# Four-layer image network with gated attention, selective scans and depthwise convolutions

A Trainium2 kernel in Tile, and a series of changes to it. Each change is traced through the code, then its result is given.

The kernel runs a gated linear-attention layer, a selective-scan layer fused with a depthwise-convolution layer, and a four-direction selective-scan layer, passing images between them through DRAM tiles. In `scan_run`, ScalarE forms `da` and most of `xbt` (GpSimd forms the last block on odd `n`), TensorE transposes into `xb`, VectorE runs `tensor_tensor_scan`, GpSimd multiplies by `cb`, and TensorE sums the states into `u.y`. Projections, norms, convolutions and preparation of later units are generators that `side.add` gives windows counted in scan steps, so their instructions interleave with the scan's. Slots per tag bound what is in flight, and the framework inserts the waits from the reads and writes in the order in which the code issues them. The depthwise convolutions that call `replicas` load shifted copies of 32 channels into the partitions of `rep` and sum the taps with a block matrix on TensorE.

## The inputs

The reference program's inputs, by name, type and shape:

~~~text
x: float32 [16, 192, 32, 32]
L0_conv_ln_w: float32 [192]
L0_conv_ln_b: float32 [192]
L0_conv_w_up: float32 [192, 768]
L0_conv_b_up: float32 [768]
L0_conv_conv_k: float32 [384, 4]
L0_conv_conv_b: float32 [384]
L0_conv_w_q: float32 [384, 384]
L0_conv_w_k: float32 [384, 384]
L0_conv_w_i: float32 [1152, 12]
L0_conv_b_i: float32 [12]
L0_conv_w_f: float32 [1152, 12]
L0_conv_b_f: float32 [12]
L0_conv_skip: float32 [384]
L0_conv_mh_w: float32 [384]
L0_conv_mh_b: float32 [384]
L0_conv_w_down: float32 [384, 192]
L0_conv_b_down: float32 [192]
L0_conv_w_lin: float32 [192, 192]
L0_conv_b_lin: float32 [192]
L0_conv_conv2_w: float32 [192, 192, 3, 3]
L0_conv_conv2_b: float32 [192]
L0_conv_bn_g: float32 [192]
L0_conv_bn_b: float32 [192]
L1_conv_norm_w: float32 [192]
L1_conv_norm_b: float32 [192]
L1_conv_skip_scale: float32 [1]
L1_conv_in_proj_w: float32 [768, 192]
L1_conv_conv_w: float32 [384, 4]
L1_conv_conv_b: float32 [384]
L1_conv_x_proj_w: float32 [44, 384]
L1_conv_dt_proj_w: float32 [384, 12]
L1_conv_dt_proj_b: float32 [384]
L1_conv_A_log: float32 [384, 16]
L1_conv_D: float32 [384]
L1_conv_out_proj_w: float32 [192, 384]
L1_conv_proj_w: float32 [192, 192]
L1_conv_proj_b: float32 [192]
L2_conv_w: float32 [192, 1, 3, 3]
L2_conv_b: float32 [192]
L2_conv_gamma: float32 [192]
L2_conv_beta: float32 [192]
L3_conv_W_in: float32 [192, 768]
L3_conv_b_in: float32 [768]
L3_conv_conv_w: float32 [384, 1, 4, 4]
L3_conv_conv_b: float32 [384]
L3_conv_x_proj_w: float32 [4, 44, 384]
L3_conv_dt_proj_w: float32 [4, 384, 12]
L3_conv_dt_proj_b: float32 [4, 384]
L3_conv_A_log: float32 [4, 384, 16]
L3_conv_Ds: float32 [4, 384]
L3_conv_ln_g: float32 [384]
L3_conv_ln_b: float32 [384]
L3_conv_W_out: float32 [384, 192]
L3_conv_b_out: float32 [192]
L3_conv_dw_w: float32 [192, 1, 3, 3]
L3_conv_dw_b: float32 [192]
L3_conv_bn_g: float32 [192]
L3_conv_bn_b: float32 [192]
L3_conv_bn_mean: float32 [192]
L3_conv_bn_var: float32 [192]
L3_conv_pw_w: float32 [192, 192]
L3_conv_pw_b: float32 [192]
L3_conv_r_w: float32 [2, 192]
L3_conv_r_b: float32 [2]
~~~

## The kernel

This version passes the check below. Parts that the changes do not touch are left out, as marked.

~~~python
import math
import numpy as np
import concourse.bacc as bacc
import concourse.bass as bass
import concourse.tile as tile
from concourse import mybir
from concourse.bass_utils import run_bass_kernel_spmd
F32 = mybir.dt.float32
AF = mybir.ActivationFunctionType
ALU = mybir.AluOpType
AX = mybir.AxisListType
PSUM = bass.MemoryType.PSUM
DRAM = bass.MemoryType.DRAM
ADD, SUB, MUL, MAX, MIN, POW = ALU.add, ALU.subtract, ALU.mult, ALU.max, ALU.min, ALU.pow
C = 192
HP = 96
DI = 384
S = 1024
W = 32
NH, DH = 12, 32
NS, RK = 16, 12
XD = RK + 2 * NS
U = 512
NCH = U // 128
EPS = 1e-5
LNEXP = "natural_log_exp_and_others"
class Pack:
    def __init__(self, parts):
        self.parts, self.cols, self.at = parts, [], {}
    def add(self, name, a):
        a = np.asarray(a, np.float32)
        self.at[name] = (sum(c.shape[1] for c in self.cols), a.shape[1])
        self.cols.append(a)
    def vec(self, name, v):
        v = np.asarray(v, np.float32)
        v = v.reshape(v.shape[0], -1)
# ... lines 37 to 41 left out
def shape_constants():
# ... lines 43 to 51 left out
    k0.add("mask", np.where(s <= t, 0.0, -1e30))
    bd = np.zeros((128, 4, 33))
    for j in range(4):
        bd[32 * j : 32 * j + 32, j] = 1.0
    k0.add("bd", bd.reshape(128, 132))
    sel = np.zeros((128, 3, 128))
    for h in range(NH):
        sel[h, h // 4, 32 * (h % 4) : 32 * (h % 4) + 32] = 1.0
    k0.add("sel", sel.reshape(128, 384))
    reset = np.ones((128, U))
    reset[:, ::128] = 0.0
    k0.add("reset", reset)
    k.add("eps", np.full((128, 1), EPS))
    k.add("eye", np.tile(np.eye(32), (4, 1)))
    row = np.zeros((128, 1))
    row[[XD, 64 + XD]] = 1.0
    k.add("ones_row", row)
    k.add("one", np.ones((128, 1)))
    k.add("mhalf", np.full((128, 48), -0.5))
    return k, k0
def taps(w):
    c, n, m = w.shape
    return np.asarray(w, np.float32).reshape(c // 32, 32, n, m).transpose(3, 1, 0, 2).reshape(32 * m, -1)
def lay_out(a):
    p96, p128 = Pack(HP), Pack(128)
    for n in ("ln_w", "ln_b", "b_down", "b_lin", "conv2_b", "bn_g", "bn_b"):
        p96.vec("0" + n, a["L0_conv_" + n])
    for n in ("b_up", "conv_k", "conv_b", "skip", "mh_w", "mh_b"):
        p128.vec("0" + n, a["L0_conv_" + n])
    gates = np.zeros((128, 2), np.float32)
    gates[:NH, 0] = a["L0_conv_b_i"]
    gates[:NH, 1] = a["L0_conv_b_f"]
    p128.add("0gates", gates)
    for n in ("norm_w", "norm_b", "proj_b"):
        p96.vec("1" + n, a["L1_conv_" + n])
    p96.add("1skip_scale", np.broadcast_to(a["L1_conv_skip_scale"].reshape(1, 1), (HP, 1)))
    p128.add("1conv_r", taps(a["L1_conv_conv_w"].reshape(DI, 1, 4)))
# ... lines 89 to 149 left out
def halves(n=S, step=512):
    return [slice(i, i + step) for i in range(0, n, step)]
def lag(n):
    for _ in range(n):
        yield
def finish(steps):
    for _ in steps:
        pass
# ... lines 158 to 160 left out
    def add(self, kind, steps, start, end):
        self.tasks.append([kind, steps, start, end, 0])
# ... lines 163 to 188 left out
class Program:
    def __init__(self, tc, ins, out, at):
        self.tc, self.nc, self.ins, self.out = tc, tc.nc, ins, out
        self.at96, self.at128, self.atc, self.atc0 = at
        self.nb = ins["x"].shape[0]
    def v96(self, name, i=0, n=1):
        o = self.at96[name][0]
        return self.p96[:, o + i : o + i + n]
# ... lines 197 to 199 left out
    def k(self, name, parts=128):
        o, n = self.atc[name]
        return self.const[:parts, o : o + n]
# ... lines 203 to 205 left out
    def load(self, pool, name, shape):
        t = pool.tile(shape, F32, name=name)
# ... lines 208 to 215 left out
    def run(self):
        tc, nc = self.tc, self.nc
        with tc.tile_pool(name="const", bufs=1) as cp, tc.tile_pool(name="scratch", bufs=1, space=DRAM) as dp:
# ... lines 219 to 221 left out
            self.y0 = dp.tile([self.nb, HP, 2, S], F32, name="y0")
            self.x2 = dp.tile([self.nb, HP, 2, S], F32, name="x2")
            self.y2 = dp.tile([self.nb, HP, 2, S], F32, name="y2")
            self.x3 = dp.tile([self.nb, HP, 2, S], F32, name="x3d")
            self.x1 = dp.tile([self.nb, HP, 2, S], F32, name="x1d")
            self.xf1 = dp.tile([self.nb, HP, 2, S], F32, name="xf1d")
            self.sz3 = dp.tile([2, 2, 128, 3, 512], F32, name="sz3")
            self.bn0 = cp.tile([HP, 2, 2], F32, name="bn0")
            self.bn2 = cp.tile([HP, 2, 2], F32, name="bn2")
# ... lines 231 to 233 left out
    def batch_norm(self, pool, g, b, into):
        nc = self.nc
        for m in range(2):
            mv = pool.tile([HP, 2], F32, name="bnmv")
            nc.vector.bn_aggr(mv, self.stats[:, m].rearrange("p a b -> p (a b)"))
            r = pool.tile([HP, 1], F32, name="bnr")
# ... lines 240 to 242 left out
            t = pool.tile([HP, 1], F32, name="bnt")
            nc.vector.tensor_tensor(t, mv[:, 0:1], into[:, m, 0:1], MUL)
            nc.vector.tensor_tensor(into[:, m, 1:2], self.v96(b, m), t, SUB)
    def group_norm(self, pool, psum, x):
        nc = self.nc
        st = pool.tile([HP, 2, 2, 6], F32, name="gnst")
        mv = pool.tile([HP, 2, 2], F32, name="gnmv")
# ... lines 250 to 253 left out
        ps = psum.tile([128, 512], F32, name="mm")
        nc.tensor.matmul(ps[:HP, :2], self.k("group", HP), mv[:, :, 0], start=True, stop=True)
        mean = pool.tile([HP, 2], F32, name="gnmean")
        nc.vector.tensor_copy(mean, ps[:HP, :2])
        d = pool.tile([HP, 2], F32, name="gnd")
        nc.vector.tensor_tensor(d, mv[:, :, 0], mean, SUB)
        q = pool.tile([HP, 2], F32, name="gnq")
        nc.vector.tensor_tensor(q, d, d, MUL)
        nc.vector.tensor_tensor(q, q, mv[:, :, 1], ADD)
        ps = psum.tile([128, 512], F32, name="mm")
        nc.tensor.matmul(ps[:HP, :2], self.k("group", HP), q, start=True, stop=True)
        r = pool.tile([HP, 2], F32, name="gnr")
# ... lines 266 to 268 left out
    def layer_norm(self, pool, psum, xs, outs, ones, p, n):
        nc = self.nc
        mean = psum.tile([128, 512], F32, name="mm")
# ... lines 272 to 275 left out
        var = psum.tile([128, 512], F32, name="mm")
        for i, o in enumerate(outs):
            sq = pool.tile([128, 512], F32, name="lnsq", bufs=1)
            nc.scalar.activation(sq[:p, :n], o, AF.Square)
            nc.tensor.matmul(var[:p, :n], ones, sq[:p, :n], start=i == 0, stop=i == len(xs) - 1)
        r = pool.tile([128, 512], F32, name="lnr", bufs=1)
# ... lines 282 to 285 left out
    def bank(self, psum, name="mm"):
        return psum.tile([128, 512], F32, name=name, bufs=1)
    def group_norm_slices(self, pool, psum, x):
        nc = self.nc
        st = pool.tile([HP, 2, 2, 6], F32, name="gnst")
        mv = pool.tile([HP, 2, 2], F32, name="gnmv")
# ... lines 292 to 295 left out
        for m in range(2):
            nc.vector.bn_aggr(mv[:, m], st[:, m].rearrange("p a b -> p (a b)"))
        yield from lag(2)
        ps = self.bank(psum)
        nc.tensor.matmul(ps[:HP, :2], self.k("group", HP), mv[:, :, 0], start=True, stop=True)
        yield
        mean = pool.tile([HP, 2], F32, name="gnmean")
        nc.vector.tensor_copy(mean, ps[:HP, :2])
        d = pool.tile([HP, 2], F32, name="gnd")
        nc.vector.tensor_tensor(d, mv[:, :, 0], mean, SUB)
        q = pool.tile([HP, 2], F32, name="gnq")
# ... lines 307 to 312 left out
        r = pool.tile([HP, 2], F32, name="gnr")
# ... lines 314 to 317 left out
    def layer_norm_slices(self, pool, psum, xs, outs, ones, p, n):
# ... lines 319 to 327 left out
        for i, o in enumerate(outs):
            sq = pool.tile([128, 512], F32, name="lnsq", bufs=1)
# ... lines 330 to 333 left out
        r = pool.tile([128, 512], F32, name="lnr", bufs=1)
# ... lines 335 to 340 left out
    def layer0(self):
        tc = self.tc
        with (
            tc.tile_pool(name="w0", bufs=1) as wp,
            tc.tile_pool(name="s0", bufs=2) as sp,
            tc.tile_pool(name="b0", bufs=2) as bp,
            tc.tile_pool(name="d0", bufs=3, space=DRAM) as dp,
            tc.tile_pool(name="ps0", bufs=2, space=PSUM) as psum,
        ):
            self.layer0_weights(wp, bp, psum)
            self.stats = wp.tile([HP, 2, 2 * self.nb, 6], F32, name="stats")
# ... lines 352 to 372 left out
    def layer0_weights(self, wp, bp, psum):
# ... lines 374 to 382 left out
        self.b_up = wp.tile([128, 6], F32, name="b_up")
        ps = psum.tile([128, 512], F32, name="mm")
# ... lines 385 to 393 left out
        self.w_g = wp.tile([128, 3, 44], F32, name="w_g")
        qt = bp.tile([128, 3, U], F32, name="q")[:, :, :DI]
        kt = bp.tile([128, 3, U], F32, name="k")[:, :, :DI]
        nc.sync.dma_start(qt, self.ins["w0_qt"])
        nc.sync.dma_start(kt, self.ins["w0_kt"])
        for c in range(3):
            ps = psum.tile([128, 512], F32, name="mm")
# ... lines 401 to 408 left out
        for i in range(2):
            v1 = wp.tile([128, NH, DH + 1], F32, name=f"v1{i}")
            nc.vector.memset(v1, 1.0)
            yp = wp.tile([HP, 2, W + 2, W + 2], F32, name=f"ypad{i}")
# ... lines 413 to 415 left out
    def layer0_conv2(self, b, part, bp, psum):
# ... lines 417 to 419 left out
        ps = psum.tile([128, 512], F32, name="conv", bufs=1)
# ... lines 421 to 429 left out
        y = bp.tile([HP, 512], F32, name="y", bufs=1)
# ... lines 431 to 433 left out
    def layer0_front(self, i, sp, bp, dp, psum):
# ... lines 435 to 438 left out
        if first:
            x = self.image[b] = bp.tile([HP, 2, S], F32, name="x", bufs=1)
# ... lines 441 to 448 left out
        xn = bp.tile([HP, 2, U], F32, name="xn", bufs=1)
# ... lines 450 to 454 left out
        xin = bp.tile([128, 3, U + 3], F32, name="xin")
# ... lines 456 to 459 left out
        xact = bp.tile([128, 3, U], F32, name="xact")
        sz = bp.tile([128, 3, U], F32, name="sz")
        for t in range(6):
            ps = psum.tile([128, 512], F32, name="mm")
# ... lines 464 to 479 left out
        xl = bp.tile([HP, 2, U], F32, name="xl")
        for m in range(2):
            ps = psum.tile([128, 512], F32, name="mm")
# ... lines 483 to 495 left out
        for w, name, scale in ((self.w_q, "q", 1.0), (self.w_k, "k", DH**-0.5)):
            o = unit[name] = bp.tile([128, 3, U], F32, name=name)
            for t in range(3):
                ps = psum.tile([128, 512], F32, name="mm")
# ... lines 500 to 520 left out
    def layer0_gates(self, unit, carry, sp, dp, psum):
        nc = self.nc
        ps = psum.tile([128, 512], F32, name="mm")
# ... lines 524 to 528 left out
        u = sp.tile([NH, U], F32, name="ug", bufs=1)
        nc.vector.tensor_scalar(u, ps[:NH], self.v128("0gates", 0)[:NH], None, ADD)
        f = sp.tile([NH, U], F32, name="fg", bufs=1)
        nc.vector.tensor_copy(f, ps[32:44])
        bf = self.v128("0gates", 1)[:NH]
        a = sp.tile([NH, U], F32, name="ag", bufs=1)
# ... lines 535 to 540 left out
        m = sp.tile([NH, U + 1], F32, name="mg", bufs=1)
# ... lines 542 to 546 left out
        unit["m"] = sp.tile([NH, 1], F32, name="mend")
        nc.vector.tensor_copy(unit["m"], m[:, U : U + 1])
        s = sp.tile([NH, U], F32, name="sg", bufs=1)
        nc.vector.tensor_tensor_scan(s, self.k0("reset", NH), f, 0.0, MUL, ADD)
        nc.vector.tensor_tensor(u, u, s, SUB)
        a = sp.tile([NH, U], F32, name="ag", bufs=1)
        nc.vector.tensor_tensor(a, s, m[:, 1:], SUB)
        unit["u"] = u
        unit["row"] = dp.tile([NH, U], F32, name="row")
        nc.sync.dma_start(unit["row"], a)
        yield
        w = unit["w"] = sp.tile([NH, NCH, 128], F32, name="wg", bufs=1)
# ... lines 559 to 564 left out
    def layer0_decays(self, unit, sp, psum):
        nc = self.nc
        ps = psum.tile([128, 512], F32, name="mm")
# ... lines 568 to 578 left out
        uw = unit["uw"] = sp.tile([128, NCH, 2, NH], F32, name="uw")
        nc.vector.tensor_copy(uw, ps[:, :n].rearrange("p (c j h) -> p c j h", c=NCH, j=2))
        dec = unit["dec"] = sp.tile([128, 3, NCH], F32, name="dec")
        nc.vector.tensor_copy(dec, ps[:, n : n + 3 * NCH].rearrange("p (g c) -> p g c", g=3))
    def layer0_weigh(self, k, bp):
        nc = self.nc
        e = k.e = bp.tile([128, NH, 128], F32, name="e")
# ... lines 586 to 589 left out
    def layer0_scores(self, k, bp, psum):
        nc = self.nc
        q, k_, xin = k.unit["q"], k.unit["k"], k.unit["xin"]
        k.s = [psum.tile([128, 3, 128], F32, name="s", bufs=4) for _ in range(4)]
# ... lines 594 to 598 left out
        k.kt = bp.tile([128, DI], F32, name="kt")
        ps = psum.tile([128, 512], F32, name="mm")
# ... lines 601 to 604 left out
        ps = psum.tile([128, 512], F32, name="mm")
# ... lines 606 to 611 left out
    def layer0_step(self, g, n, chunks, sp, bp, psum):
# ... lines 613 to 618 left out
        if k:
            ev = k.e.rearrange("p (i j) t -> p j i t", j=4)
            p = []
            for j in range(4):
                p.append(bp.tile([128, 3, 128], F32, name="p", bufs=3))
                nc.vector.tensor_tensor(p[j], k.s[j], ev[:, j], MUL)
            vr = bp.tile([128, NH, DH + 1], F32, name="vr", bufs=1)
# ... lines 626 to 634 left out
            if g % (S // 128):
                it = psum.tile([128, 512], F32, name="mm")
# ... lines 637 to 641 left out
                h = bp.tile([128, NH, DH + 1], F32, name="h")
# ... lines 643 to 646 left out
            num = psum.tile([128, NH, DH + 1], F32, name="num", bufs=1)
# ... lines 648 to 650 left out
            if it is None:
                h = bp.tile([128, NH, DH + 1], F32, name="h")
# ... lines 653 to 666 left out
    def layer0_state(self, k, vr, last, bp, psum):
        nc = self.nc
        ps = psum.tile([128, 512], F32, name="mm")
# ... lines 670 to 674 left out
        new = k.state = bp.tile([128, 3, 132], F32, name="state")
# ... lines 676 to 684 left out
    def layer0_norm(self, k, h, sp, bp):
        nc = self.nc
        x = h[:, :, :DH]
        mean = sp.tile([128, NH], F32, name="mhm")
        nc.vector.tensor_reduce(mean, x, AX.X, ADD)
        nc.vector.tensor_scalar(mean, mean, 1.0 / DH, None, MUL)
        hs = k.hs = bp.tile([128, NH, DH], F32, name="hs")
        nc.gpsimd.tensor_tensor(hs, x, mean[:, :, None].to_broadcast([128, NH, DH]), SUB)
        sq = bp.tile([128, NH, DH], F32, name="sq", bufs=1)
        nc.scalar.activation(sq, hs, AF.Square)
        d = sp.tile([128, NH], F32, name="den")
        nc.vector.tensor_tensor(d, h[:, :, DH], h[:, :, DH], MUL)
        nc.vector.tensor_scalar(d, d, 1.0, EPS, MAX, MUL)
        var = sp.tile([128, NH], F32, name="mhv")
# ... lines 699 to 703 left out
    def layer0_output(self, k, bp, psum):
        nc = self.nc
        if k.c == 0:
            k.unit["ht"] = bp.tile([128, 3, U], F32, name="ht", bufs=1)
        ht = k.unit["ht"][:, :, k.tok]
        ps = psum.tile([128, 512], F32, name="mm")
# ... lines 710 to 717 left out
    def layer0_down(self, unit, psum):
# ... lines 719 to 722 left out
        for m in range(2):
            ps = psum.tile([128, 512], F32, name="mm")
# ... lines 725 to 733 left out
    def scan_rows(self, seen, w_x, n, bp, dp, psum):
# ... lines 735 to 741 left out
        dbl = bp.tile([m, 512], F32, name="dbl", bufs=n)
        nc.scalar.activation(dbl, ps[:m], AF.Identity, bias=self.k("ones_row", m))
        row = dp.tile([n, NS, 512], F32, name="row", bufs=5)
# ... lines 745 to 751 left out
        bt = bp.tile([128, 4, n, NS], F32, name="bt", bufs=4)
# ... lines 753 to 757 left out
    def scan_prep(self, u, rows, q, xc, xt, new, w_dt, bp, psum):
        nc = self.nc
        ident = self.k("ident")
        dbl, row, bt = rows
        dbl = dbl[64 * q : 64 * q + XD + 1]
        u.row, u.bt = row[q], bt[:, :, q]
        u.dt = bp.tile([128, 3, 512], F32, name="dt")
        for t in range(3):
            ps = self.bank(psum, "mp")
            nc.tensor.matmul(ps, w_dt[:, t * 128 : (t + 1) * 128], dbl, start=True, stop=True)
            yield from lag(2)
            e = bp.tile([128, 512], F32, name="lnsq", bufs=1)
            nc.scalar.activation(e, ps, AF.Abs)
# ... lines 771 to 774 left out
        u.ut = bp.tile([128, 4, DI], F32, name="ut")
        flat, xflat = u.ut.rearrange("p c d -> p (c d)"), xt.rearrange("p c d -> p (c d)")
        blocks = [divmod(i, 3) for i in range(12)]
        if new:
            rows = xc[:, :, 512 * u.half : 512 * u.half + 512]
            for j in range(3):
                ps = self.bank(psum, "mp")
# ... lines 782 to 787 left out
        for j in range(3):
# ... lines 789 to 794 left out
            yield
        u.ready = True
    def scan_run(self, units, side, bp, psum):
        nc = self.nc
        ident = self.k("ident")
        steps = [(u, n) for u in units for n in range(NS)]
        xbt, xb, da, h = {}, {}, {}, {}
        last = []
        def in_order(ins):
            if last:
                self.tc.add_manual_dep(
                    ins.ins, last.pop(), mybir.DependencyInfo(mybir.DependencyClass.NoSync, mybir.DependencyReason.DATA)
                )
            last.append(ins.ins.name)
        def times_b(i):
            if i >= len(steps):
                return
            u, n = steps[i]
            assert u.ready
            t = xbt[i] = bp.tile([128, 4, DI], F32, name="xbt")
            for c in range(4):
                b = u.bt[:, c, n : n + 1]
                if c == 3 and n % 2:
                    nc.gpsimd.tensor_scalar(t[:, c], u.ut[:, c], b, None, MUL)
                else:
                    nc.scalar.activation(t[:, c], u.ut[:, c], AF.Copy, scale=b)
            c_n = u.c[n] = bp.tile([128, 512], F32, name="cb", bufs=4)
            nc.sync.dma_start(c_n, u.row[n : n + 1, :].partition_broadcast(128))
        def decay(i, t):
            if i >= len(steps):
                return
            u, n = steps[i]
            da[i, t] = bp.tile([128, 512], F32, name="da", bufs=5)
            nc.scalar.activation(da[i, t], u.dt[:, t], AF.Exp, scale=u.neg_a(t, n))
        def turn(i, t):
            if i >= len(steps):
                return
            xb[i, t] = psum.tile([128, 512], F32, name="xb", bufs=3)
            for c in range(4):
                in_order(nc.tensor.transpose(
                    xb[i, t][:, c * 128 : (c + 1) * 128], xbt[i][:, c, t * 128 : (t + 1) * 128], ident
                ))
        def scan(i, t):
            u, n = steps[i]
            first = u.carry_in is None
            if t == 0:
                h[i] = bp.tile([128, 3, 512], F32, name="h", bufs=4)
            hv, dv, xv = h[i][:, t], da.pop((i, t)), xb.pop((i, t))
            if u.rev:
                hv, dv, xv = hv[:, ::-1], dv[:, ::-1], xv[:, ::-1]
            nc.vector.tensor_tensor_scan(hv, dv, xv, 0.0 if first else u.carry_in[:, n, t : t + 1], MUL, ADD)
        def times_c(i):
            u, n = steps[i]
            if u.carry_out is not None:
                end = 0 if u.rev else 511
                nc.gpsimd.tensor_copy(u.carry_out[:, n], h[i][:, :, end])
            nc.gpsimd.tensor_tensor(h[i], h[i], u.c.pop(n)[:, None, :].to_broadcast([128, 3, 512]), MUL)
        def total(i, part):
            if i < 0:
                return
            u, n = steps[i]
            if n == 0 and part == 0:
                u.y = psum.tile([128, 12, 128], F32, name="y", bufs=1)
            for j in range(4 * part, 4 * part + 4):
                c, t = divmod(j, 3)
                in_order(nc.tensor.matmul(
                    u.y[:, j], h[i][:, t, c * 128 : (c + 1) * 128], ident, is_transpose=True,
                    start=n == 0 and j % 4 == 0, stop=n == NS - 1, skip_group_check=True,
                ))
            if part == 2:
                h.pop(i)
                if n == NS - 1:
                    u.finish(u.y.rearrange("p a b -> p (a b)"))
# ... lines 868 to 891 left out
    def skip(self, d, x, into):
        self.nc.gpsimd.tensor_tensor(into, x, d[:, None, :].to_broadcast([128, 4, DI]), MUL)
        yield
# ... lines 895 to 899 left out
    def layer12(self):
        tc = self.tc
        with (
            tc.tile_pool(name="w1", bufs=1) as wp,
            tc.tile_pool(name="s1", bufs=2) as sp,
            tc.tile_pool(name="b1", bufs=2) as bp,
            tc.tile_pool(name="d1", bufs=3, space=DRAM) as dp,
            tc.tile_pool(name="ps1", bufs=2, space=PSUM) as psum,
        ):
            self.layer1_weights(wp, dp, psum)
            self.rep = 18 * (W + 2), 8
            self.stats = wp.tile([HP, 2, 2 * self.nb, 6], F32, name="stats")
# ... lines 912 to 914 left out
            def prep(u):
                u.xt = bp.tile([128, 4, DI], F32, name="xtok", bufs=1)
                xc = self.image[u.b]["xc"]
                rows = yield from self.scan_rows(xc[:, :, 512 * u.half : 512 * u.half + 512], w_x, 1, bp, dp, psum)
                yield from self.scan_prep(u, rows, 0, xc, u.xt, True, self.w_dt, bp, psum)
            def skip(u):
                u.sum = bp.tile([128, 4, DI], F32, name="ysum", bufs=1)
                yield from self.skip(self.d, u.xt, u.sum)
            carry = [wp.tile([128, NS, 3], F32, name=f"carry{i}") for i in range(2)]
# ... lines 924 to 930 left out
            for b in range(self.nb):
                at = 2 * NS * b
                if b:
                    side.add("gate", self.layer1_gated(units[2 * b - 1], psum), at + 2, at + 3.6)
                    side.add("out", self.layer1_out(b - 1, bp, psum), at + 3.6, at + 6)
                side.add("skip", skip(units[2 * b]), at + 3.8, at + 4)
                side.add("prep", prep(units[2 * b + 1]), at + 4, at + 14)
                side.add("silu", self.layer1_gate(b, bp, psum), at + 6, at + 9)
                if b:
                    side.add("tail", self.layer12_tail(b - 1, sp, bp, dp, psum), at + 9, at + 13.5)
                if b + 1 < self.nb:
                    side.add("front", self.layer1_front(b + 1, sp, bp, psum), at + 13.5, at + 17.5)
                    side.add("conv", self.layer1_conv(b + 1, bp, psum), at + 17.5, at + 24.6)
                side.add("gate", self.layer1_gated(units[2 * b], psum), at + 18, at + 20)
                side.add("skip", skip(units[2 * b + 1]), at + 20, at + 20.2)
                if b + 1 < self.nb:
                    side.add("prep", prep(units[2 * b + 2]), at + 24.7, at + 30)
                if b:
                    side.add("local", self.layer2(b - 1, bp, psum), at + 26.2, at + 32)
            finish(self.layer1_front(0, sp, bp, psum))
            finish(self.layer1_conv(0, bp, psum))
            finish(prep(units[0]))
            self.scan_run(units, side, bp, psum)
            b = self.nb - 1
            finish(self.layer1_gated(units[-1], psum))
            finish(self.layer1_out(b, bp, psum))
            finish(self.layer12_tail(b, sp, bp, dp, psum))
            finish(self.layer2(b, bp, psum))
            self.batch_norm(sp, "2gamma", "2beta", self.bn2)
    def layer1_gated(self, u, psum):
        sz = self.image[u.b]["sz"]
        h = slice(512 * u.half, 512 * u.half + 512)
        for t in range(3):
            ps = self.bank(psum, "mp")
            self.untranspose(u.sum, t, ps)
            yield
            self.nc.vector.tensor_tensor(sz[:, t, h], sz[:, t, h], ps, MUL)
            yield
    def tap_blocks(self, pool, name, vec, bufs=None):
        p, n = vec.shape
        t = pool.tile([p, n, 32], F32, name=name, bufs=bufs)
        self.nc.gpsimd.tensor_tensor(
            t, self.k("eye", p)[:, None, :].to_broadcast([p, n, 32]), vec[:, :, None].to_broadcast([p, n, 32]), MUL
        )
        return t
    def replicas(self, bp, src, at, taps, n):
        tiles = []
        pitch = src.shape[1]
        for g in range(src.shape[0] // 32):
            t = bp.tile([128, self.rep[0]], F32, name="rep", bufs=self.rep[1])
            rows = bass.AP(src.tensor, src.offset + 32 * g * pitch + at, [[1, taps], [pitch, 32], [1, n]])
            self.nc.sync.dma_start(t[: 32 * taps, :n], rows)
            tiles.append(t[: 32 * taps])
        return tiles
    def depthwise(self, ps, blocks, reps, side):
        width = W + side - 1
        for r in range(side):
            for g, rep in enumerate(reps):
                seen = rep[:, : (15 + side) * width].rearrange("p (a b) -> p a b", b=width)[:, r : r + 16, :W]
                self.nc.tensor.matmul(
                    ps[32 * g : 32 * g + 32], blocks[:, g * side + r], seen,
                    start=r == 0, stop=r == side - 1, skip_group_check=True,
                )
            yield
    def fold_norm(self, wp, psum, w, m_tiles, bias_in, bias, wname, bname, name):
        nc = self.nc
        p = w.shape[2] // m_tiles
        t = wp.tile([p, m_tiles], F32, name=name)
# ... lines 999 to 1011 left out
    def layer1_weights(self, wp, dp, psum):
# ... lines 1013 to 1022 left out
        self.neg_a = wp.tile([128, 3 * NS], F32, name="neg_a")
        nc.scalar.activation(self.neg_a, self.v128("1A_log", 0, 3 * NS), AF.Exp)
        nc.vector.tensor_scalar(self.neg_a, self.neg_a, -1.0, None, MUL)
        self.d = wp.tile([128, DI], F32, name="d")
# ... lines 1027 to 1029 left out
        self.xin = [[dp.tile([128, 3 + S], F32, name=f"xin{i}{t}", bufs=1) for t in range(3)] for i in range(2)]
        zeros = wp.tile([128, 3], F32, name="zeros")
# ... lines 1032 to 1034 left out
        t = wp.tile([HP, 2, W + 2, W + 2], F32, name="xpad")
        nc.gpsimd.memset(t, 0.0)
        self.xpad = t
    def layer1_front(self, b, sp, bp, psum):
        nc = self.nc
        x = bp.tile([HP, 2, S], F32, name="x1", bufs=1)
        nc.sync.dma_start(x, self.ins["x"][b].rearrange("(m p) t -> p m t", p=HP))
        xf = bp.tile([HP, 2, S], F32, name="xf", bufs=1)
        nc.sync.dma_start(xf, self.y0[b])
        yield from lag(4)
        for m in range(2):
            for h in halves():
                ps = self.bank(psum)
                nc.scalar.activation(
                    xf[:, m, h], xf[:, m, h], AF.Identity, bias=self.bn0[:, m, 1:2], scale=self.bn0[:, m, 0:1]
                )
                nc.vector.scalar_tensor_tensor(ps[:HP], xf[:, m, h], 0.01, xf[:, m, h], MUL, MAX)
                nc.vector.tensor_tensor(x[:, m, h], x[:, m, h], ps[:HP], ADD)
                yield
        nc.sync.dma_start(self.x1[b], x)
        mean, r, _ = yield from self.group_norm_slices(sp, psum, x)
        for m in range(2):
            nc.vector.tensor_scalar(xf[:, m], x[:, m], mean[:, m : m + 1], r[:, m : m + 1], SUB, MUL)
        nc.sync.dma_start(self.xf1[b], xf)
        yield
        xn = x
        for h in halves():
            yield from self.layer_norm_slices(
                bp, psum, [xf[:, m, h] for m in range(2)], [xn[:, m, h] for m in range(2)],
                self.k("ones192", HP), HP, 512,
            )
        for t in range(3):
            for h in halves():
                ps = self.bank(psum)
                for m in range(2):
                    nc.tensor.matmul(
                        ps, self.w_in[:, m, t * 128 : (t + 1) * 128], xn[:, m, h], start=m == 0, stop=m == 1
                    )
                yield from lag(2)
                o = bp.tile([128, 512], F32, name="o")
                nc.scalar.activation(o, ps, AF.Identity, bias=self.b_in[:, t : t + 1])
                nc.sync.dma_start(self.xin[b % 2][t][:, 3 + h.start : 3 + h.stop], o)
                yield
        self.image[b]["xn"] = xn
    def layer1_conv(self, b, bp, psum):
        nc = self.nc
        xc = self.image[b]["xc"] = bp.tile([128, 3, S], F32, name="xc", bufs=1)
        parts = [(t, h) for t in range(3) for h in halves()]
        def load(t, h):
            return self.replicas(bp, self.xin[b % 2][t], h.start, 4, 512)
        reps = load(*parts[0])
        yield
        for i, (t, h) in enumerate(parts):
            ahead = load(*parts[i + 1]) if i < 5 else None
            yield from lag(6)
            ps = self.bank(psum)
            for g, rep in enumerate(reps):
                nc.tensor.matmul(
                    ps[32 * g : 32 * g + 32], self.t_conv[:, 4 * t + g], rep[:, :512],
                    start=True, stop=True, skip_group_check=True,
                )
            reps = ahead
            yield from lag(2)
            nc.vector.tensor_scalar(xc[:, t, h], ps, self.v128("1conv_b", t), None, ADD)
        yield
        self.silu(xc)
        yield
    def silu(self, x):
        self.nc.scalar.activation(x, x, AF.Silu)
        self.tc.keep_in_program_order(self.nc.scalar.preload_act_table_set(LNEXP))
    def layer1_gate(self, b, bp, psum):
        nc = self.nc
        xn = self.image[b]["xn"]
        assert b == 0 or "sz" not in self.image[b - 1]
        sz = bp.tile([128, 3, S], F32, name="sz", bufs=1)
        self.image[b]["sz"] = sz
        for t in range(3):
            for h in halves():
# ... lines 1113 to 1122 left out
    def layer1_out(self, b, bp, psum):
        nc = self.nc
        sz = self.image[b].pop("sz")
        x = self.image[b]["xt"] = bp.tile([HP, 2, S], F32, name="xt", bufs=1)
        nc.sync.dma_start(x, self.xf1[b])
        yield
        for h in halves():
            for m in range(2):
                ps = self.bank(psum)
                for t in range(3):
                    nc.tensor.matmul(
                        ps[:HP], self.w_out[:, t, m * HP : (m + 1) * HP], sz[:, t, h], start=t == 0, stop=t == 2
                    )
                yield
                nc.vector.scalar_tensor_tensor(
                    x[:, m, h], x[:, m, h], self.v96("1skip_scale"), ps[:HP], MUL, ADD
                )
                yield
    def layer12_tail(self, b, sp, bp, dp, psum):
        nc = self.nc
        x = self.image[b]["xt"]
        for h in halves():
            o = []
            for m in range(2):
                o.append(bp.tile([128, 512], F32, name="o"))
# ... lines 1148 to 1174 left out
        xr = self.image[b]["xr"] = dp.tile([2, HP, (W + 2) ** 2], F32, name="xr2")
        nc.sync.dma_start(xr.rearrange("m p t -> p m t"), self.xpad.rearrange("p m a b -> p m (a b)"))
    def layer2(self, b, bp, psum):
        nc = self.nc
        xr = self.image.pop(b)["xr"]
        parts = [(m, i) for m in range(2) for i in range(2)]
        def load(m, i):
            return self.replicas(bp, xr[m], 16 * i * (W + 2), 3, 18 * (W + 2) - 2)
        reps = load(*parts[0])
        yield
        for j, (m, i) in enumerate(parts):
            ahead = load(*parts[j + 1]) if j < 3 else None
            yield from lag(6)
            ps = self.bank(psum)
            yield from self.depthwise(ps, self.t_dw[:, 9 * m : 9 * m + 9], reps, 3)
            reps = ahead
            yield from lag(2)
            y2 = bp.tile([128, 512], F32, name="o")[:HP]
            nc.scalar.activation(y2, ps[:HP], AF.Identity, bias=self.v96("2b", m))
            nc.vector.bn_stats(self.stats[:, m, 2 * b + i], y2)
            nc.sync.dma_start(self.y2[b, :, m, i * 512 : (i + 1) * 512], y2)
        yield
    def layer3(self):
        tc = self.tc
        with (
            tc.tile_pool(name="w3", bufs=1) as wp,
            tc.tile_pool(name="s3", bufs=2) as sp,
            tc.tile_pool(name="b3", bufs=2) as bp,
            tc.tile_pool(name="d3", bufs=3, space=DRAM) as dp,
            tc.tile_pool(name="ps3", bufs=2, space=PSUM) as psum,
        ):
# ... lines 1206 to 1209 left out
            carry = [wp.tile([128, NS, 3], F32, name=f"carry{i}") for i in range(2)]
# ... lines 1211 to 1220 left out
            def prep(u):
                im = self.image[u.b]
                pair, q = u.k % 2, u.k // 2
                if u.k < 2 and u.half == 0:
                    im["xtok"] = bp.tile([128, 8, DI], F32, name="xtok", bufs=1)
                    if u.k == 0:
                        im["xrows"] = dp.tile([S, DI], F32, name="xrows")
                    else:
                        for c in range(8):
                            self.nc.sync.dma_start(
                                im["xtok"][:, c],
                                im["xrows"].rearrange("(h w) d -> w h d", w=W)[4 * c : 4 * c + 4],
                            )
                xt = im["xtok"][:, 4 * u.half : 4 * u.half + 4]
                if u.k < 2:
                    seen = im["xc"].rearrange("p t (h w) -> p t w h" if u.colmajor else "p t (h w) -> p t h w", w=W)
                    im["rows", u.half] = yield from self.scan_rows(
                        seen[:, :, 16 * u.half : 16 * u.half + 16, :],
                        [self.w_x[:, t, pair] for t in range(3)], 2, bp, dp, psum,
                    )
                yield from self.scan_prep(
                    u, im["rows", u.half], q, im["xc"], xt, u.k == 0,
                    self.w_dt[64 * q : 64 * q + XD + 1, pair], bp, psum,
                )
                if u.k == 0:
                    self.nc.sync.dma_start(
                        im["xrows"][512 * u.half : 512 * u.half + 512].rearrange("(c p) d -> p c d", p=128), xt
                    )
            def skip(b):
                im = self.image[b]
                im["sum"] = bp.tile([128, 8, DI], F32, name="ysum", bufs=1)
                for i in range(2):
                    c = slice(4 * i, 4 * i + 4)
                    yield from self.skip(self.d, im["xtok"][:, c], im["sum"][:, c])
            for b in range(self.nb):
                at = 8 * NS * b
                if b:
# ... lines 1258 to 1260 left out
                for j in range(1, 8):
                    side.add("prep", prep(units[8 * b + j]), at + 16 * j - 15, at + 16 * j - 3)
                if b + 1 < self.nb:
                    side.add("front", self.layer3_front(b + 1, sp, bp, dp, psum), at + 36.5, at + 66)
                side.add("rows", self.layer3_rows(b, bp, psum), at + 66.2, at + 72)
                if b + 1 < self.nb:
                    side.add("xc", self.layer3_xc(b + 1, bp, dp, psum), at + 76, at + 112)
                if b + 1 < self.nb:
                    side.add("prep", prep(units[8 * b + 8]), at + 113, at + 125)
            finish(self.layer3_front(0, sp, bp, dp, psum))
            finish(self.layer3_xc(0, bp, dp, psum))
            finish(prep(units[0]))
            self.scan_run(units, side, bp, psum)
            finish(self.layer3_columns(self.nb - 1, psum))
            finish(self.layer3_tail(self.nb - 1, bp, psum))
    def layer3_sum(self, u, y, bp):
        im = self.image[u.b]
        if u.k == 1 and u.half == 0:
            im["sum"] = bp.tile([128, 8, DI], F32, name="ysum", bufs=1)
        t = im["sum"][:, 4 * u.half : 4 * u.half + 4].rearrange("p c d -> p (c d)")
        if u.k == 1:
            self.nc.scalar.copy(t, y)
        else:
            self.add_sum(t, y)
    def layer3_rows(self, b, bp, psum):
        im = self.image[b]
        v = im["v"] = bp.tile([128, 3, S], F32, name="v", bufs=1)
        for t in range(3):
            for i, h in enumerate(halves()):
                ps = self.bank(psum)
                self.untranspose(im["sum"][:, 4 * i : 4 * i + 4], t, ps)
                yield from lag(2)
                self.nc.scalar.copy(v[:, t, h], ps)
                yield
    def layer3_columns(self, b, psum):
        im = self.image[b]
        v = im["v"].rearrange("p t (h w) -> p t w h", w=W)
        for t in range(3):
            for i in range(2):
                ps = self.bank(psum)
                self.untranspose(im["sum"][:, 4 * i : 4 * i + 4], t, ps)
                yield
                o = v[:, t, 16 * i : 16 * i + 16]
                self.nc.vector.tensor_tensor(o, o, ps.rearrange("p (w h) -> p w h", h=W), ADD)
                yield
    def layer3_weights(self, wp, bp, dp):
# ... lines 1307 to 1309 left out
        self.w_dt = wp.tile([64 + XD + 1, 2, DI], F32, name="w3_dt")
# ... lines 1311 to 1313 left out
        self.neg_a = wp.tile([128, 12 * NS], F32, name="neg_a3")
        nc.scalar.activation(self.neg_a, self.v128("3A_log", 0, 12 * NS), AF.Exp)
        nc.vector.tensor_scalar(self.neg_a, self.neg_a, -1.0, None, MUL)
        self.d = wp.tile([128, DI], F32, name="d3")
        ds = bp.tile([128, 3, 512], F32, name="tmp", bufs=1).rearrange("p a b -> p (a b)")
        nc.sync.dma_start(ds, self.ins["d3"].partition_broadcast(128))
        nc.vector.tensor_reduce(self.d, ds.rearrange("p (k d) -> p d k", k=4), AX.X, ADD)
        self.t_conv = dp.tile([3, 128, 16, 32], F32, name="t_conv3", bufs=1)
# ... lines 1322 to 1325 left out
        self.l_bn = wp.tile([HP, 2, 2], F32, name="l_bn")
# ... lines 1327 to 1333 left out
        self.xin = wp.tile([128, W + 3, W + 3], F32, name="xin3")
        nc.gpsimd.memset(self.xin, 0.0)
        self.xpad = wp.tile([HP, 2, W + 2, W + 2], F32, name="xpad3")
        nc.gpsimd.memset(self.xpad, 0.0)
    def layer3_front(self, b, sp, bp, dp, psum):
        nc = self.nc
        xpad = self.xpad
        x = bp.tile([HP, 2, S], F32, name="x3", bufs=1)
        nc.sync.dma_start(x, self.x2[b])
        for m in range(2):
            y2 = bp.tile([128, 3, 512], F32, name="tmp", bufs=1).rearrange("p a b -> p (a b)")[:HP, :S]
# ... lines 1345 to 1353 left out
        for m in range(2):
            nc.vector.tensor_scalar(
                xpad[:, m, 1 : 1 + W, 1 : 1 + W], x[:, m].rearrange("p (a b) -> p a b", b=W),
                mean[:, m : m + 1], r[:, m : m + 1], SUB, MUL,
            )
        yield
        xr = dp.tile([2, HP, (W + 2) ** 2], F32, name="xr2")
        nc.sync.dma_start(xr.rearrange("m p t -> p m t"), xpad.rearrange("p m a b -> p m (a b)"))
        wts = yield from self.router(sp, psum, d, r)
        wb = sp.tile([HP, 2], F32, name="wb")
        nc.vector.tensor_scalar(wb, self.v96("3b_out", 0, 2), wts[:, 0:1], None, MUL)
        nc.vector.scalar_tensor_tensor(wb, self.v96("3pw_b", 0, 2), wts[:, 1:2], wb, MUL, ADD)
        yield
        for i in range(2):
            sz = bp.tile([128, 3, 512], F32, name="tmp", bufs=1)
# ... lines 1369 to 1381 left out
        for i, h in enumerate(halves()):
            l = bp.tile([128, 3, 512], F32, name="tmp", bufs=1)[:HP]
# ... lines 1384 to 1393 left out
            for m in range(2):
                ps = self.bank(psum)
                for k in range(2):
                    nc.tensor.matmul(
                        ps[:HP], self.w_pw[:, k, m * HP : (m + 1) * HP], l[:, k], start=k == 0, stop=k == 1
                    )
                yield from lag(2)
                nc.scalar.activation(ps[:HP], ps[:HP], AF.Identity, bias=wb[:, m : m + 1], scale=wts[:, 1:2])
                yield
                nc.vector.tensor_tensor(x[:, m, h], x[:, m, h], ps[:HP], ADD)
                yield
        nc.sync.dma_start(self.x3[b], x)
        self.image[b] = {"wts": wts}
    def layer3_xc(self, b, bp, dp, psum):
        nc = self.nc
        xpad, xin = self.xpad, self.xin
        xc = self.image[b]["xc"] = bp.tile([128, 3, S], F32, name="xc", bufs=1)
        scratch = {}
        def project(t):
            for i in range(2):
                ps = self.bank(psum)
                for m in range(2):
                    nc.tensor.matmul(
                        ps, self.w_in[:, m, t * 128 : (t + 1) * 128],
                        xpad[:, m, 1 + 16 * i : 17 + 16 * i, 1 : 1 + W], start=m == 0, stop=m == 1,
                    )
                yield from lag(2)
                nc.scalar.activation(
                    xin[:, 1 + 16 * i : 17 + 16 * i, 1 : 1 + W], ps.rearrange("p (a b) -> p a b", b=W),
                    AF.Identity, bias=self.v128("3b_in", t),
                )
                yield
            scratch[t] = dp.tile([128, (W + 3) ** 2], F32, name="xr")
            nc.sync.dma_start(scratch[t], xin.rearrange("p a b -> p (a b)"))
        yield from project(0)
        for t in range(3):
            blocks = bp.tile([128, 16, 32], F32, name="taps", bufs=1)
            nc.sync.dma_start(blocks, self.t_conv[t])
            for i, h in enumerate(halves()):
                reps = self.replicas(bp, scratch[t], 16 * i * (W + 3), 4, 19 * (W + 3) - 3)
                if i == 0 and t < 2:
                    yield from project(t + 1)
                yield from lag(4 if i == 0 and t < 2 else 10)
                ps = self.bank(psum)
                yield from self.depthwise(ps, blocks, reps, 4)
                yield
                nc.vector.tensor_scalar(xc[:, t, h], ps, self.v128("3conv_b", t), None, ADD)
        yield
        self.silu(xc)
        yield
    def layer3_tail(self, b, bp, psum):
        nc = self.nc
        im = self.image.pop(b)
        wts, v = im["wts"], im["v"]
        for i, h in enumerate(halves()):
            sz = bp.tile([128, 3, 512], F32, name="tmp", bufs=1)
            nc.sync.dma_start(sz, self.sz3[b % 2, i])
            vs = [v[:, t, h] for t in range(3)]
            yield from self.layer_norm_slices(bp, psum, vs, vs, self.k("ones384"), 128, 512)
            for t in range(3):
                nc.scalar.activation(
                    v[:, t, h], v[:, t, h], AF.Identity, bias=self.v128("3ln_b", t), scale=self.v128("3ln_g", t)
                )
            yield
            nc.gpsimd.tensor_tensor(v[:, :, h], v[:, :, h], sz, MUL)
            yield
        for m in range(2):
            for h in halves():
                x = bp.tile([HP, 512], F32, name="xt")
                nc.sync.dma_start(x, self.x3[b, :, m, h])
                yield from lag(3)
                ps = self.bank(psum)
                for t in range(3):
                    nc.tensor.matmul(
                        ps[:HP], self.w_out[:, t, m * HP : (m + 1) * HP], v[:, t, h], start=t == 0, stop=t == 2
                    )
                yield
                nc.vector.scalar_tensor_tensor(x, ps[:HP], wts[:, 0:1], x, MUL, ADD)
                nc.sync.dma_start(self.out[b, m * HP : (m + 1) * HP, h], x)
                yield
    def router(self, sp, psum, d, r):
        nc = self.nc
        xm = sp.tile([HP, 2], F32, name="xm")
        nc.vector.tensor_tensor(xm, d, r, MUL)
        wide = sp.tile([HP, 2, HP], F32, name="wide", bufs=1)
        for m in range(2):
            nc.vector.tensor_copy(wide[:, m], xm[:, m : m + 1].to_broadcast([HP, HP]))
        yield from lag(2)
        ps = self.bank(psum)
        for m in range(2):
            nc.tensor.matmul(ps[:HP, :2], wide[:, m], self.v96("3r_w", 2 * m, 2), start=m == 0, stop=m == 1)
        yield
        e = sp.tile([HP, 2], F32, name="re")
        nc.vector.tensor_tensor(e, ps[:HP, :2], self.v96("3r_b", 0, 2), ADD)
        top = sp.tile([HP, 1], F32, name="rt")
        nc.vector.tensor_tensor(top, e[:, 0:1], e[:, 1:2], MAX)
        nc.vector.tensor_scalar(e, e, top, None, SUB)
        yield from lag(3)
        nc.scalar.activation(e, e, AF.Exp)
        yield
        nc.vector.tensor_tensor(top, e[:, 0:1], e[:, 1:2], ADD)
        nc.vector.reciprocal(top, top)
        nc.vector.tensor_scalar(e, e, top, None, MUL)
        yield
        return e
def kernel(**inputs):
# ... lines 1500 to 1502 left out
    ins = {
        k: nc.dram_tensor(k, a.shape, mybir.dt.from_np(a.dtype), kind="ExternalInput").ap()
# ... lines 1505 to 1507 left out
    out = nc.dram_tensor("out", arrays["x"].shape, F32, kind="ExternalOutput").ap()
# ... lines 1509 to 1513 left out
~~~

## The check

Each version is built for the chip and then run in the instruction-level simulator with its race detector on. The run must end, and the outputs must be finite and agree with the reference within bounds. A version can fail by a data race (a PSUM bank conflict among them), a semaphore race, a deadlock, NaN or inf, wrong values, a read of memory that it has not written, or a refusal by the build. The simulator fills memory that was never written with NaN and refuses most reads of bytes that still belong to an earlier tile. Tile gives a tile its slot at its first write; tiles of one tag take their slots in the order in which the code first writes them, while other ready work may be reordered; a deadlock over slots is found when the kernel is built.

## Change 1, to the kernel above

~~~diff
--- before.py
+++ after.py
@@ -62,7 +62,8 @@
     reset[:, ::128] = 0.0
     k0.add("reset", reset)
     k.add("eps", np.full((128, 1), EPS))
-    k.add("eye", np.tile(np.eye(32), (4, 1)))
+    for n in (3, 4):
+        k.add(f"eye{n}", np.repeat(np.eye(32), n, axis=0)[np.arange(128) % (32 * n)])
     row = np.zeros((128, 1))
     row[[XD, 64 + XD]] = 1.0
     k.add("ones_row", row)
@@ -71,7 +72,7 @@
     return k, k0
 def taps(w):
     c, n, m = w.shape
-    return np.asarray(w, np.float32).reshape(c // 32, 32, n, m).transpose(3, 1, 0, 2).reshape(32 * m, -1)
+    return np.asarray(w, np.float32).reshape(c // 32, 32, n, m).transpose(1, 3, 0, 2).reshape(32 * m, -1)
 def lay_out(a):
     p96, p128 = Pack(HP), Pack(128)
     for n in ("ln_w", "ln_b", "b_down", "b_lin", "conv2_b", "bn_g", "bn_b"):
@@ -940,13 +941,13 @@
                     side.add("tail", self.layer12_tail(b - 1, sp, bp, dp, psum), at + 9, at + 13.5)
                 if b + 1 < self.nb:
                     side.add("front", self.layer1_front(b + 1, sp, bp, psum), at + 13.5, at + 17.5)
-                    side.add("conv", self.layer1_conv(b + 1, bp, psum), at + 17.5, at + 24.6)
+                    side.add("conv", self.layer1_conv(b + 1, bp, psum), at + 17.5, at + 22.4)
                 side.add("gate", self.layer1_gated(units[2 * b], psum), at + 18, at + 20)
                 side.add("skip", skip(units[2 * b + 1]), at + 20, at + 20.2)
                 if b + 1 < self.nb:
-                    side.add("prep", prep(units[2 * b + 2]), at + 24.7, at + 30)
+                    side.add("prep", prep(units[2 * b + 2]), at + 22.5, at + 29.5)
                 if b:
-                    side.add("local", self.layer2(b - 1, bp, psum), at + 26.2, at + 32)
+                    side.add("local", self.layer2(b - 1, bp, psum), at + 23, at + 31)
             finish(self.layer1_front(0, sp, bp, psum))
             finish(self.layer1_conv(0, bp, psum))
             finish(prep(units[0]))
@@ -970,7 +971,7 @@
         p, n = vec.shape
         t = pool.tile([p, n, 32], F32, name=name, bufs=bufs)
         self.nc.gpsimd.tensor_tensor(
-            t, self.k("eye", p)[:, None, :].to_broadcast([p, n, 32]), vec[:, :, None].to_broadcast([p, n, 32]), MUL
+            t, self.k(f"eye{p // 32}", p)[:, None, :].to_broadcast([p, n, 32]), vec[:, :, None].to_broadcast([p, n, 32]), MUL
         )
         return t
     def replicas(self, bp, src, at, taps, n):
@@ -978,7 +979,7 @@
         pitch = src.shape[1]
         for g in range(src.shape[0] // 32):
             t = bp.tile([128, self.rep[0]], F32, name="rep", bufs=self.rep[1])
-            rows = bass.AP(src.tensor, src.offset + 32 * g * pitch + at, [[1, taps], [pitch, 32], [1, n]])
+            rows = bass.AP(src.tensor, src.offset + 32 * g * pitch + at, [[pitch, 32], [1, taps], [1, n]])
             self.nc.sync.dma_start(t[: 32 * taps, :n], rows)
             tiles.append(t[: 32 * taps])
         return tiles
@@ -1191,6 +1192,7 @@
             yield from lag(2)
             y2 = bp.tile([128, 512], F32, name="o")[:HP]
             nc.scalar.activation(y2, ps[:HP], AF.Identity, bias=self.v96("2b", m))
+            yield from lag(2)
             nc.vector.bn_stats(self.stats[:, m, 2 * b + i], y2)
             nc.sync.dma_start(self.y2[b, :, m, i * 512 : (i + 1) * 512], y2)
         yield
@@ -1254,14 +1256,17 @@
                     yield from self.skip(self.d, im["xtok"][:, c], im["sum"][:, c])
             for b in range(self.nb):
                 at = 8 * NS * b
-                if b:
+                if b == 0:
+                    side.add("local", self.layer3_local(0, sp, bp, psum), at + 2, at + 35)
+                else:
                     side.add("columns", self.layer3_columns(b - 1, psum), at + 2, at + 8)
                     side.add("tail", self.layer3_tail(b - 1, bp, psum), at + 8, at + 36)
                 side.add("skip", skip(b), at + 14, at + 17)
                 for j in range(1, 8):
                     side.add("prep", prep(units[8 * b + j]), at + 16 * j - 15, at + 16 * j - 3)
                 if b + 1 < self.nb:
-                    side.add("front", self.layer3_front(b + 1, sp, bp, dp, psum), at + 36.5, at + 66)
+                    side.add("front", self.layer3_front(b + 1, sp, bp, dp, psum), at + 36.5, at + 43)
+                    side.add("local", self.layer3_local(b + 1, sp, bp, psum), at + 43, at + 66)
                 side.add("rows", self.layer3_rows(b, bp, psum), at + 66.2, at + 72)
                 if b + 1 < self.nb:
                     side.add("xc", self.layer3_xc(b + 1, bp, dp, psum), at + 76, at + 112)
@@ -1359,7 +1364,13 @@
         yield
         xr = dp.tile([2, HP, (W + 2) ** 2], F32, name="xr2")
         nc.sync.dma_start(xr.rearrange("m p t -> p m t"), xpad.rearrange("p m a b -> p m (a b)"))
-        wts = yield from self.router(sp, psum, d, r)
+        self.image[b] = {"norm": (d, r), "x": x, "xr": xr}
+    def layer3_local(self, b, sp, bp, psum):
+        nc = self.nc
+        xpad = self.xpad
+        im = self.image[b]
+        x, xr = im.pop("x"), im.pop("xr")
+        wts = yield from self.router(sp, psum, *im.pop("norm"))
         wb = sp.tile([HP, 2], F32, name="wb")
         nc.vector.tensor_scalar(wb, self.v96("3b_out", 0, 2), wts[:, 0:1], None, MUL)
         nc.vector.scalar_tensor_tensor(wb, self.v96("3pw_b", 0, 2), wts[:, 1:2], wb, MUL, ADD)
@@ -1403,7 +1414,7 @@
                 nc.vector.tensor_tensor(x[:, m, h], x[:, m, h], ps[:HP], ADD)
                 yield
         nc.sync.dma_start(self.x3[b], x)
-        self.image[b] = {"wts": wts}
+        im["wts"] = wts
     def layer3_xc(self, b, bp, dp, psum):
         nc = self.nc
         xpad, xin = self.xpad, self.xin
~~~

The change lays out `taps`, the `eye3`/`eye4` constants and `replicas` by channel then tap, moves several side-task windows, adds a `lag` in `layer2`, and splits `layer3_local` out of `layer3_front`. Two things are to be checked: whether `taps`, `tap_blocks` and `replicas` give each partition the same channel and tap, and whether `layer3_local` finds `x`, `xr`, `norm` and `xpad` intact in its window.

`transpose(1, 3, 0, 2)` puts channel, tap, group, row in that order, so row `p` from `taps` holds channel `p // m`, tap `p % m`. In `replicas`, `[[pitch, 32], [1, taps], [1, n]]` makes partition `p` of `rep` channel `p // taps` shifted by `p % taps`. `np.repeat(np.eye(32), n, axis=0)` is one-hot at column `p // n`, and `f"eye{p // 32}"` gives `eye4` for 128 rows and `eye3` for 96. All three read `p` alike, so each output channel sums its own taps.

`x` has the single `x3` slot and `xpad` is one tile. `layer3_front(b + 1, ...)` writes both in 36.5 to 43; `layer3_local` follows in 43 to 66, and for image 0 in 2 to 35, before image 1's front. The next front comes 128 steps later, after `nc.sync.dma_start(self.x3[b], x)` and after `layer3_xc` has read `xpad` in 76 to 112. The norm tiles have two slots, with one claim per image, and `xr2` is a new DRAM tile for each image. All four arrive intact.

In layer12 the convolution's window closes at 22.4, ahead of `prep` at 22.5 and `layer2` at 23.

Verdict: it passes the check.

Result: the version passed the check.

## Change 2, to the kernel above

~~~diff
--- before.py
+++ after.py
@@ -944,9 +944,9 @@
                 side.add("gate", self.layer1_gated(units[2 * b], psum), at + 18, at + 20)
                 side.add("skip", skip(units[2 * b + 1]), at + 20, at + 20.2)
                 if b + 1 < self.nb:
-                    side.add("prep", prep(units[2 * b + 2]), at + 24.7, at + 30)
+                    side.add("prep", prep(units[2 * b + 2]), at + 22.5, at + 29.5)
                 if b:
-                    side.add("local", self.layer2(b - 1, bp, psum), at + 26.2, at + 32)
+                    side.add("local", self.layer2(b - 1, bp, psum), at + 23, at + 31)
             finish(self.layer1_front(0, sp, bp, psum))
             finish(self.layer1_conv(0, bp, psum))
             finish(prep(units[0]))
~~~

The change starts the `prep` task for `units[2 * b + 2]` at 22.5 and the `layer2` task at 23, leaving the `layer1_conv` window at 17.5 to 24.6. Two things are to be checked: whether every write of `xc`, including its `silu`, is issued before `prep` reads it, and whether `layer1_conv` and `layer2` can share the `rep` and `mm` slots without a circular wait.

`layer1_conv` yields 51 times: once after its first load, eight times in each of six parts, and before and after `self.silu(xc)`. Parts run `t` outermost, so the two writes for `t == 2` follow yields 41 and 49, and the `silu` follows yield 50. The window for them is 17.5 to 24.6. `prep` for that image opens at 22.5, when 5.0 of the 7.1 steps are gone and yield 41 has not been reached, and it passes all three `t` of `xc` to `scan_rows`.

A read waits only for writes issued before it in the code. `xc` has `bufs=1`, so the `t == 2` block still holds the earlier image's bytes, which the new tile has not written, and the read of `xc` is refused. A chip would consume those stale values, and the written blocks without `silu`.

For the slots, both generators claim a part's `rep` tiles before its `mm` bank, and no load stands between `self.bank(psum)` and the evacuation. Neither generator claims a new `rep` slot while it holds `mm`, and by 23 the convolution's last load, which follows yield 33, has been issued, so no circle forms; the early read decides.

Verdict: it reads memory that it has not written, or goes out of bounds.

Result: the version read memory that it had not written, or went out of bounds.

~~~text
RuntimeError: Attempt to read data for sbuf tensor xc_20681 (id: 2885) accessed memory that's potentially conflicting with
  - xc_19481 (line 1081, 
~~~

## Change 3, on top of change 1

~~~diff
--- before.py
+++ after.py
@@ -72,7 +72,7 @@
     return k, k0
 def taps(w):
     c, n, m = w.shape
-    return np.asarray(w, np.float32).reshape(c // 32, 32, n, m).transpose(1, 3, 0, 2).reshape(32 * m, -1)
+    return np.asarray(w, np.float32).reshape(c // 32, 32, n, m).transpose(3, 1, 0, 2).reshape(32 * m, -1)
 def lay_out(a):
     p96, p128 = Pack(HP), Pack(128)
     for n in ("ln_w", "ln_b", "b_down", "b_lin", "conv2_b", "bn_g", "bn_b"):
~~~

The change restores the transpose `(3, 1, 0, 2)` in `taps`, so that its rows run by tap and then channel. Two things are to be checked: whether the row order from `taps` matches the order in which `replicas` fills the partitions of `rep`, and whether the `eye3` and `eye4` rows used by `tap_blocks` put each tap value in its own channel's column.

`transpose(3, 1, 0, 2)` orders the axes as tap, channel, group, row, so row `p` from `taps` holds channel `p % 32` and tap `p // 32`. `replicas` still uses `[[pitch, 32], [1, taps], [1, n]]`, which gives partition `p` of `rep` channel `p // taps` shifted by `p % taps`. With four taps the two agree only where `32 * t + c == 4 * c + t`, at `p` 0 and 127 out of 128; with three taps, only at 0 and 95 out of 96.

`eye4` is one-hot at column `p // 4` and `eye3` at `p // 3`, so `tap_blocks` places row `p`'s value in the column of the channel that `rep` holds, not the channel the weight came from. Output channel 1 of a four-tap group sums partitions 4 to 7: its own four shifts, multiplied by tap 0 of channels 4, 5, 6 and 7.

Shapes, tile sizes, dependencies and finiteness are unchanged, so nothing refuses the build or the reads. The depthwise products use other channels' weights, `1conv_r` in `layer1_conv` among them, and the output is wrong.

Verdict: it gives wrong values.

Result: the version gave wrong values.

~~~text
output 0 (16, 192, 32, 32): relative error 5.255e-01 (under 2e-2 is asked for); farthest at (11, 136, 6, 14): 0.6101489663124084 for 6.066861629486084
~~~
